# Alternating two halves of the staging buffer for projected rows between the engine that fills it and the table store

A Trainium2 kernel in raw Bass, reviewed for correctness before it was run.

## The reference

~~~python
import numpy as np
import jax
import jax.numpy as jnp
def _softmax(x, axis=-1):
    return jax.nn.softmax(x, axis=axis)
def _gelu(x):
    return jax.nn.gelu(x, approximate=True)
def _silu(x):
    return jax.nn.silu(x)
def _sigmoid(x):
    return jax.nn.sigmoid(x)
def _layernorm(x, axis=-1, eps=1e-05):
    m = jnp.mean(x, axis=axis, keepdims=True)
    v = jnp.var(x, axis=axis, keepdims=True)
    return (x - m) / jnp.sqrt(v + eps)
def _scatter_add(tgt, idx, src, axis=0):
    return tgt.at[idx].add(src)
def _segment_sum(src, seg, n):
    return jax.ops.segment_sum(src, seg, n)
kernel_name = 'mk_gnn_preln_d2_gnn_r16_b16f2f'
def setup_inputs(seed: int=0):
    np.random.seed(seed)
    _w = jnp.asarray
    def _rec_inputs():
        import jax
        import jax.numpy as jnp
        _gk = jax.random.key(seed)
        x = -0.0003713 + 1 * jax.random.normal(jax.random.fold_in(_gk, 1), (6250, 256), jnp.float32)
        src = jax.random.randint(jax.random.fold_in(_gk, 2), (100000,), 0, 6250, jnp.int32)
        dst = jax.random.randint(jax.random.fold_in(_gk, 3), (100000,), 0, 6250, jnp.int32)
        _o = jnp.argsort(dst, stable=True)
        src = src[_o]
        dst = dst[_o]
        return (x, src, dst)
    x, src, dst = _rec_inputs()
    def _L0_gnn_setup():
        import jax, jax.numpy as jnp
        import numpy as np
        N_NODES = 3125
        N_EDGES = 50000
        HIDDEN = 256
        K_HOP = 3
        key = jax.random.key(seed)
        k1, k2, k3, k4 = jax.random.split(key, 4)
        x = jax.random.normal(k1, (N_NODES, HIDDEN), dtype=jnp.float32)
        W = jax.random.normal(k2, (K_HOP, HIDDEN, HIDDEN), dtype=jnp.float32) / jnp.sqrt(HIDDEN).astype(jnp.float32)
        b = jnp.zeros((K_HOP, HIDDEN), dtype=jnp.float32)
        src = jax.random.randint(k3, (N_EDGES,), 0, N_NODES, dtype=jnp.int32)
        dst = jax.random.randint(k4, (N_EDGES,), 0, N_NODES, dtype=jnp.int32)
        return {'x': x, 'W': W, 'b': b, 'src': src, 'dst': dst}
    _L0_gnn_all = _L0_gnn_setup()
    _L0_gnn_in = {k: v for k, v in _L0_gnn_all.items() if k in ('W', 'b')}
    del _L0_gnn_all
    def _L1_gnn_setup():
        import jax, jax.numpy as jnp
        import numpy as np
        N, E = (3125, 50000)
        H, C_IN, C_HID, C_OUT = (4, 256, 64, 64)
        NEG_SLOPE = 0.2
        def leaky_relu(x, s=NEG_SLOPE):
            return jnp.where(x >= 0, x, s * x)
        def gat_conv(x, src, dst, W, att_src, att_dst, bias, n_nodes):
            Hh, Cc = (att_src.shape[1], att_src.shape[2])
            h = (x @ W).reshape(n_nodes, Hh, Cc)
            a_src = (h * att_src).sum(-1)
            a_dst = (h * att_dst).sum(-1)
            alpha = leaky_relu(a_src[src] + a_dst[dst])
            m = jax.ops.segment_max(alpha, dst, num_segments=n_nodes)
            e = jnp.exp(alpha - m[dst])
            denom = jax.ops.segment_sum(e, dst, num_segments=n_nodes)
            w = e / jnp.clip(denom, 1e-16)[dst]
            out = jax.ops.segment_sum(w[:, :, None] * h[src], dst, num_segments=n_nodes)
            return out.reshape(n_nodes, Hh * Cc) + bias
        key = jax.random.key(seed)
        ks = jax.random.split(key, 10)
        glorot = lambda k, shp: jax.random.normal(k, shp, jnp.float32) * np.sqrt(2.0 / (shp[0] + shp[-1]))
        return {'x': jax.random.normal(ks[0], (N, C_IN), jnp.float32), 'edge_index': jax.random.randint(ks[1], (2, E), 0, N, jnp.int32), 'W1': glorot(ks[2], (C_IN, H * C_HID)), 'att_src1': glorot(ks[3], (1, H, C_HID)), 'att_dst1': glorot(ks[4], (1, H, C_HID)), 'b1': jnp.zeros((H * C_HID,), jnp.float32), 'W2': glorot(ks[5], (H * C_HID, H * C_OUT)), 'att_src2': glorot(ks[6], (1, H, C_OUT)), 'att_dst2': glorot(ks[7], (1, H, C_OUT)), 'b2': jnp.zeros((H * C_OUT,), jnp.float32)}
    _L1_gnn_all = _L1_gnn_setup()
    _L1_gnn_in = {k: v for k, v in _L1_gnn_all.items() if k in ('W1', 'att_src1', 'att_dst1', 'b1', 'W2', 'att_src2', 'att_dst2', 'b2')}
    del _L1_gnn_all
    return {'x': x, 'src': src, 'dst': dst, 'L0_gnn_W': _L0_gnn_in['W'], 'L0_gnn_b': _L0_gnn_in['b'], 'L1_gnn_W1': _L1_gnn_in['W1'], 'L1_gnn_att_src1': _L1_gnn_in['att_src1'], 'L1_gnn_att_dst1': _L1_gnn_in['att_dst1'], 'L1_gnn_b1': _L1_gnn_in['b1'], 'L1_gnn_W2': _L1_gnn_in['W2'], 'L1_gnn_att_src2': _L1_gnn_in['att_src2'], 'L1_gnn_att_dst2': _L1_gnn_in['att_dst2'], 'L1_gnn_b2': _L1_gnn_in['b2']}
def reference(x, src, dst, L0_gnn_W, L0_gnn_b, L1_gnn_W1, L1_gnn_att_src1, L1_gnn_att_dst1, L1_gnn_b1, L1_gnn_W2, L1_gnn_att_src2, L1_gnn_att_dst2, L1_gnn_b2):
    import jax
    import jax.numpy as jnp
    def _L0_gnn_ref(x, W, b, src, dst):
        import jax, jax.numpy as jnp
        import numpy as np
        N_NODES = 3125
        N_EDGES = 50000
        HIDDEN = 256
        K_HOP = 3
        N = x.shape[0]
        ones = jnp.ones(src.shape[0], dtype=x.dtype)
        out_deg = jax.ops.segment_sum(ones, src, num_segments=N)
        in_deg = jax.ops.segment_sum(ones, dst, num_segments=N)
        out_norm = jnp.clip(out_deg, 1.0, None) ** (-0.5)
        in_norm = jnp.clip(in_deg, 1.0, None) ** (-0.5)
        k_hop = W.shape[0]
        h = x
        for i in range(k_hop):
            h = h * out_norm[:, None]
            h = jax.ops.segment_sum(h[src], dst, num_segments=N)
            h = h * in_norm[:, None]
            h = h @ W[i] + b[i]
            if i < k_hop - 1:
                h = jax.nn.relu(h)
        return h
    def _L1_gnn_ref(x, edge_index, W1, att_src1, att_dst1, b1, W2, att_src2, att_dst2, b2):
        import jax, jax.numpy as jnp
        import numpy as np
        N, E = (3125, 50000)
        H, C_IN, C_HID, C_OUT = (4, 256, 64, 64)
        NEG_SLOPE = 0.2
        def leaky_relu(x, s=NEG_SLOPE):
            return jnp.where(x >= 0, x, s * x)
        def gat_conv(x, src, dst, W, att_src, att_dst, bias, n_nodes):
            Hh, Cc = (att_src.shape[1], att_src.shape[2])
            h = (x @ W).reshape(n_nodes, Hh, Cc)
            a_src = (h * att_src).sum(-1)
            a_dst = (h * att_dst).sum(-1)
            alpha = leaky_relu(a_src[src] + a_dst[dst])
            m = jax.ops.segment_max(alpha, dst, num_segments=n_nodes)
            e = jnp.exp(alpha - m[dst])
            denom = jax.ops.segment_sum(e, dst, num_segments=n_nodes)
            w = e / jnp.clip(denom, 1e-16)[dst]
            out = jax.ops.segment_sum(w[:, :, None] * h[src], dst, num_segments=n_nodes)
            return out.reshape(n_nodes, Hh * Cc) + bias
        n = x.shape[0]
        loops = jnp.arange(n, dtype=edge_index.dtype)
        src = jnp.concatenate([edge_index[0], loops])
        dst = jnp.concatenate([edge_index[1], loops])
        h1 = gat_conv(x, src, dst, W1, att_src1, att_dst1, b1, n)
        h1 = jax.nn.relu(h1)
        out = gat_conv(h1, src, dst, W2, att_src2, att_dst2, b2, n)
        return out
    edge_index = jnp.stack([src, dst])
    h = jnp.maximum(_layernorm(x, axis=-1), 0.0)
    x = x + _L0_gnn_ref(h, L0_gnn_W, L0_gnn_b, src, dst)
    h = jnp.maximum(_layernorm(x, axis=-1), 0.0)
    x = x + _L1_gnn_ref(h, edge_index, L1_gnn_W1, L1_gnn_att_src1, L1_gnn_att_dst1, L1_gnn_b1, L1_gnn_W2, L1_gnn_att_src2, L1_gnn_att_dst2, L1_gnn_b2)
    return x
_drawn_inputs = setup_inputs
def setup_inputs(seed=0):
    import zlib
    import numpy as np
    out = dict(_drawn_inputs(seed))
    spreads = {'L0_gnn_b': (0.0, 0.1), 'L1_gnn_b1': (0.0, 0.1), 'L1_gnn_b2': (0.0, 0.1)}
    factors = {'L1_gnn_att_dst1': 165.991, 'L1_gnn_att_src2': 22.502, 'L1_gnn_att_dst2': 110.337}
    for name, (base, spread) in spreads.items():
        noise = np.random.default_rng([zlib.crc32(name.encode()), seed]).standard_normal(out[name].shape)
        drawn = base * np.exp(spread * noise) if base else spread * noise
        out[name] = jnp.asarray(drawn.astype(out[name].dtype))
    for name, factor in factors.items():
        out[name] = (out[name] * factor).astype(out[name].dtype)
    return out
~~~

## The kernel before

This version passed the check below.

Parts that the change does not touch are left out, as marked.

~~~python
import concourse.bass as bass
from concourse import mybir
from contextlib import ExitStack
F32 = mybir.dt.float32
BF16 = mybir.dt.bfloat16
I32 = mybir.dt.int32
ALU = mybir.AluOpType
ACT = mybir.ActivationFunctionType
AX = mybir.AxisListType
P = 128
N = 6250
E = 100000
C = 256
H = 4
CH = C // H
HOPS = 3
LAYERS = 2
NT = -(-N // P)
NFULL = N // P
NREST = N - NFULL * P
EC = -(-E // P)
EPAD = EC * P - E
G = 16
GB = 4
NG = -(-(EC + NT - 1) // G)
NG += -NG % GB
S = NG * G
Q = G // 4
SB = -(-(S + 2 * G + 4) // P)
SX = SB * P
OUTSIDE = 50 * P
BIG = 1e30
EPS = 1e-5
SLOPE = 0.2
AW = C + 2 * H
TW = C + H
PW = C + 2 * H
RING = GB * G
U = 32
UH = U // 2
AHEAD = 3
OHR = 4
LW = 3 * 2 * H
TB = 7
NI = NT // TB
XB = 4
HB = 17
NH = EC // (2 * HB)
DVEC = 2 * CH
CR = U
assert EC % (2 * HB) == 0 and NT % TB == 0 and S % U == 0 and  S >= EC + NT - 1
def gnn(nc, x, src, dst, gw, gb, w1, as1, ad1, b1, w2, as2, ad2, b2, out):
    ctx = ExitStack()
    with ctx:
        def sb(name, shape, dt=F32):
            return ctx.enter_context(nc.sbuf_tensor(name, shape, dt))
        def sem(name):
            return ctx.enter_context(nc.semaphore(name))
        def dram(name, shape, dt=F32):
            return nc.dram_tensor(name, shape, dt, kind="Internal").ap()
# ... lines 61 to 80 left out
        ones = sb("ones", [P, P])
        zrow = sb("zrow", [P, AW])
        onorm = sb("onorm", [P, NT])
        inorm = sb("inorm", [P, NT])
# ... lines 85 to 89 left out
        wc = sb("wc", [P, 2 * C])
        wcat = sb("wcat", [P, 2 * PW])
        bias = sb("bias", [P, C])
        att = sb("att", [P, 2 * C])
        nb = sb("nb", [P, 2 * C])
        aT = sb("aT", [P, 2 * C])
        tmp = sb("tmp", [P, 2 * C])
        tv = sb("tv", [P, NT * 2 * H])
        tvb = sb("tvb", [P, NT * LW], BF16)
        ohT_room = sb("ohT_room", [P, SX])
# ... lines 100 to 119 left out
        cin = sb("cin", [H * G, 2])
        cw = sb("cw", [1, H * G])
        dw = sb("dw", [1, H * G])
        co = sb("co", [1, H * G])
        do = sb("do", [1, H * G])
        rlast = sb("rlast", [1, GB])
        nxt = sb("nxt", [1, H])
        sm4 = sb("sm4", [1, 4 * H + 1])
        lf = sb("lf", [1, H])
        resc = sb("resc", [P, H])
        es = sb("es", [P, NT * H])
        rs = sb("rs", [P, NT * H])
        main = [ctx.enter_context(nc.psum_tensor(f"main{i}", [P, 512], F32)) for i in range(4)]
        pso = [ctx.enter_context(nc.psum_tensor(f"pso{i}", [P, 512], F32)) for i in range(2)]
        psad = ctx.enter_context(nc.psum_tensor("psad", [P, 512], F32))
        psb = ctx.enter_context(nc.psum_tensor("psb", [P, 512], F32))
        ring3 = ring[:, :].rearrange("p (s w) -> p s w", w=AW)
        acc3 = acc[:, :].rearrange("p (t w) -> p t w", w=AW)
        xr = ring[:, 0:NT * C].rearrange("p (t c) -> p t c", c=C)
        xa = acc[:, 0:NT * C].rearrange("p (t c) -> p t c", c=C)
        x1_in = oh[:, 0:XB * TB * C].rearrange("p (b t c) -> p b t c", b=XB, c=C)
        stage = oh[:, 0:2 * TB * AW].rearrange("p (b t w) -> p b t w", b=2, w=AW)
        stat3 = stat[:, :].rearrange("p (t k) -> p t k", k=2)
        tv3 = tv[:, :].rearrange("p (t k) -> p t k", k=2 * H)
        es3 = es[:, :].rearrange("p (t h) -> p t h", h=H)
        rs3 = rs[:, :].rearrange("p (t h) -> p t h", h=H)
        ad3 = ad[:, :].rearrange("p (b g k) -> p b g k", b=2, k=LW)
        def hg(ap):
            return ap.rearrange("p (h g) -> p h g", h=H)
        def logits_of(b):
            return (ad3[:, b % 2, :, 0:H].rearrange("p g h -> p h g"), ad3[:, b % 2, :, H:2 * H].rearrange("p g h -> p h g"))
        def slot(b):
            return ring3[:, b * G:(b + 1) * G, :]
        lin = ring[:, 0:EC].bitcast(I32)
        lo_i = ring[:, EC:2 * EC].bitcast(I32)
        hi_i = ring[:, 2 * EC:3 * EC].bitcast(I32)
        lo_b = ring[:, 3 * EC:3 * EC + EC // 2].bitcast(BF16)
        hi_b = ring[:, 3 * EC + EC // 2:4 * EC].bitcast(BF16)
        dlin = ring[:, 4 * EC:5 * EC].bitcast(I32)
        dlin_f = ring[:, 5 * EC:6 * EC]
        sgn = ring[:, 6 * EC:7 * EC]
        o_lo, o_hi = 7 * EC, 7 * EC + HB * P
        oh_lo = ring[:, o_lo:o_hi].bitcast(BF16).rearrange("p (b k n) -> p b k n", b=2, n=P)
# ... lines 163 to 188 left out
        o_c += 8 * SB + P + 2
        assert o_c <= RING * AW
        srow = oh[:, 0:SX].bitcast(I32)
        drow = oh[:, SX:2 * SX].bitcast(I32)
        key = oh[:, 2 * SX:2 * SX + SB * (P + 2)].rearrange("p (b e) -> p b e", e=P + 2)
        o_k = 2 * SX + SB * (P + 2)
        srowf = oh[:, o_k:o_k + SX]
        dl = oh[:, o_k + SX:o_k + 2 * SX]
        sfr = oh[:, o_k + 2 * SX:o_k + 3 * SX]
        assert o_k + 3 * SX <= RING * P
        efr = ohT_room[:, :]
# ... lines 200 to 203 left out
        def b3(ap):
            return ap.rearrange("p (b e) -> p b e", e=P)
        def bc(ap, shape):
            return ap.to_broadcast(shape)
# ... lines 208 to 237 left out
        acc_clear = sem("acc_clear")
        table_stored = sem("table_stored")
        gathered = [sem(f"gathered{j}") for j in range(U)]
        idx_in = [sem(f"idx_in{j}") for j in range(GB)]
# ... lines 242 to 254 left out
        proj_read = sem("proj_read")
        staged = sem("staged")
        mid_ready = sem("mid_ready")
        back_in = sem("back_in")
# ... lines 259 to 274 left out
        expo_ready = sem("expo_ready")
        lf_done = sem("lf_done")
        e_ready = sem("e_ready")
        factor_ready = sem("factor_ready")
        weighted_v = sem("weighted_v")
        weighted_a = sem("weighted_a")
        self_ready = sem("self_ready")
        nself = sem("nself")
        def tile_number(value):
            return nc.s_assert_within(value, 0, NT - 1, skip_runtime_bounds_check_because="clamped on the chip before it is packed")
        ONES_COL = C
        FLAG_INCS = 16 * (2 * H + 3)
        LEAD = 3
        MARKS = GB * 26
        HALF = 2 * P
        def oh_base(k):
            return k * (S + AHEAD)
        QT = (NG + 2) * Q + 2
        QL = QT + 1
        TURN_AT = (2, 6, 10, 13)
        LOGITS_AT = [max(j // 2, j - 3) for j in range(G)]
        def rows_of(tab, i, width):
            return tab.rearrange("(t p) c -> p t c", p=P)[:, bass.ds(i * TB, TB), 0:width]
        block = ctx.enter_context(nc.Block())
        @block.sync
        def _(sp):
            sp.dma_start(src_pad.rearrange("a b -> (a b)")[0:E].rearrange("(k f) -> k f", k=16),
                         src.rearrange("(k f) -> k f", k=16)).then_inc(edges_in, 16)
            sp.dma_start(dst_pad.rearrange("a b -> (a b)")[0:E].rearrange("(k f) -> k f", k=16),
                         dst.rearrange("(k f) -> k f", k=16)).then_inc(edges_in, 16)
            for q in range(7):
                sp.dma_start(xa[:, q * TB:min((q + 1) * TB, NFULL), :],
                             x[q * TB * P:min((q + 1) * TB, NFULL) * P, :].rearrange("(t p) c -> p t c", p=P)
                             ).then_inc(x_in, 16)
            sp.wait_ge(pads_set, 2)
            sp.dma_start(xa[0:NREST, NFULL, :], x[NFULL * P:N, :]).then_inc(x_in, 16)
            sp.dma_start(src_pad[EC - 1:EC, P - EPAD:P], padi[0:1, 0:EPAD]).then_inc(pads_out, 16)
            sp.dma_start(dst_pad[EC - 1:EC, P - EPAD:P], padi[0:1, 0:EPAD]).then_inc(pads_out, 16)
            sp.dma_start(keys[0:1, 0:1], strayf[0:1, 0:1]).then_inc(pads_out, 16)
            sp.dma_start(keys[0:1, SX * P + 1:SX * P + 2], strayf[0:1, 1:2]).then_inc(pads_out, 16)
            sp.wait_ge(edges_in, 32)
            sp.wait_ge(pads_out, 64)
            sp.dma_start(lin, src_pad.rearrange("a b -> (a b)").rearrange("(p f) -> p f", p=P)).then_inc(lin_in, 16)
            sp.wait_ge(lin_in, 16)
            sp.dma_start(dlin, dst_pad.rearrange("a b -> (a b)").rearrange("(p f) -> p f", p=P)).then_inc(lin_in, 16)
            sp.wait_ge(chunks_ready, 2)
            sp.dma_start(keys[0:1, 1:1 + SX * P].rearrange("o (b p e) -> (o p) b e", p=P, e=P),
                         key[:, :, 1:P + 1]).then_inc(key_out, 16)
            with nc.allow_non_contiguous_dma(reason="one element of each step"):
                sp.dma_start(tile_of.rearrange("o (b p) -> (o p) b", p=P), tsc).then_inc(tiles_out, 16)
                sp.wait_ge(key_out, 16)
                kv = keys[0:1, 0:SX * P].rearrange("o (b p e) -> (o p) b e", p=P, e=P)
                sp.dma_start(key[:, :, 0:1], kv[:, :, 0:1]).then_inc(key_edge, 16)
                kn = keys[0:1, 2:SX * P + 2].rearrange("o (b p e) -> (o p) b e", p=P, e=P)
                sp.dma_start(key[:, :, P + 1:P + 2], kn[:, :, P - 1:P]).then_inc(key_edge, 16)
                sp.wait_ge(tiles_out, 16)
                sp.dma_start(trow[0:1, :], tile_of).then_inc(tiles_in, 16)
                sp.wait_ge(flags_ready, 1)
                sp.dma_start(start_rows.rearrange("(b p) e -> p b e", p=P), b3(sfr)).then_inc(flags_out, 16)
                sp.dma_start(end_rows.rearrange("(b p) e -> p b e", p=P), b3(efr)).then_inc(flags_out, 16)
                sp.dma_start(start_any.rearrange("o (b p) -> (o p) b", p=P), sany).then_inc(flags_out, 16)
                sp.dma_start(end_any.rearrange("o (b p) -> (o p) b", p=P), eany).then_inc(flags_out, 16)
            for q in range(NI):
                sp.wait_ge(ln_rows, TB * (q + 1))
                sp.dma_start(conv_tab[0].rearrange("(t p) c -> p t c", p=P)[:, q * TB:(q + 1) * TB, :],
                             xa[:, q * TB:(q + 1) * TB, :]).then_inc(table_stored, 16)
            def store_stage(table, width, m):
                with nc.sync.Fori(0, NI) as i:
                    sp.wait_ge(staged, 2 + m * NT + i * TB + TB)
                    sp.dma_start(rows_of(table, i, width), stage[:, 0, :, 0:width]).then_inc(table_stored, 16)
            def fetch_idx(b, col, width):
                sp.dma_start(idx[:, b * G:b * G + width], sidx[:, bass.ds(col, width)]).then_inc(idx_in[b], 16)
            for k in range(HOPS):
                if k:
                    sp.wait_ge(staged, 2 + k * NT)
                sp.dma_start(wc[:, :].rearrange("p (b n) -> p b n", b=2),
                             gw[k].rearrange("(b p) n -> p b n", p=P)).then_inc(w_in, 16)
                sp.dma_start(bias[:, :], gb[k:k + 1, :].to_broadcast([P, C])).then_inc(w_in, 16)
                if k == 0:
                    sp.wait_ge(steps_ready, 1)
                with nc.sync.Fori(0, S // U) as i:
                    for b in range(2):
                        sp.wait_ge(products_done, k * S + i * U + (b + 1) * UH)
                        fetch_idx(b, i * U + b * UH, UH)
                if k < HOPS - 1:
                    store_stage(conv_tab[k + 1], C, k)
                else:
                    sp.wait_ge(added, 4 + HOPS * S)
                    for q in range(NI):
                        a, b = q * TB, min((q + 1) * TB, NFULL)
                        sp.dma_start(xr[:, a:b, :], x[a * P:b * P, :].rearrange("(t p) c -> p t c", p=P)
                                     ).then_inc(back_in, 16)
                        if q == 0:
                            sp.dma_start(xr[0:NREST, NFULL, :], x[NFULL * P:N, :]).then_inc(rest_in, 16)
                        sp.wait_ge(back_in, 16 * (q + 1))
                    with nc.sync.Fori(0, NI) as i:
                        sp.wait_ge(mid_ready, i * TB + TB)
                        sp.dma_start(rows_of(x1_tab, i, C), acc3[:, bass.ds(i * TB, TB), 0:C]).then_inc(stored, 16)
            def load_weights(l):
                w, s_, d_ = ((w1, as1, ad1), (w2, as2, ad2))[l]
                if l:
                    sp.wait_ge(projected, 2 + (HOPS + l) * NT)
                    sp.wait_ge(wcat_ready, l)
                sp.dma_start(wcat[:, :].rearrange("p (b n) -> p b n", b=2)[:, :, 0:C],
                             w.rearrange("(b p) n -> p b n", p=P)).then_inc(w_in, 16)
                sp.dma_start(att[:, 0:C], s_.rearrange("o h c -> o (h c)").to_broadcast([P, C])).then_inc(w_in, 16)
                sp.dma_start(att[:, C:2 * C], d_.rearrange("o h c -> o (h c)").to_broadcast([P, C])).then_inc(w_in, 16)
            load_weights(0)
            for l in range(LAYERS):
                store_stage(attn_tab[l], TW, HOPS - 1 + l)
                sp.wait_ge(mid_ready, (l + 1) * NT)
                sp.dma_start(bias[:, :], (b1, b2)[l].rearrange("(o c) -> o c", o=1).to_broadcast([P, C])).then_inc(w_in, 16)
                if l == 0:
                    sp.wait_ge(flags_out, 64)
                def fetch_group(it, b, last=False):
                    sp.wait_ge(expo_ready, it * GB + (l * (NG + 1) + b + 1))
                    g0 = (it * GB + b) * G
                    if not last:
                        fetch_idx(b, g0, G)
                    for h in range(H):
                        sp.dma_start(sfl[h * G:(h + 1) * G, b * P:(b + 1) * P],
                                     start_rows[bass.ds(g0, G), :]).then_inc(flags_in[b], 16)
                        sp.dma_start(efl[h * G:(h + 1) * G, b * P:(b + 1) * P],
                                     end_rows[bass.ds(g0, G), :]).then_inc(flags_in[b], 16)
                    o = b * H * G
                    for to, of, at in ((hg(rsf[0:1, o:o + H * G])[:, :, 1:G], start_any, g0),
                                       (hg(ref[0:1, o:o + H * G])[:, :, 0:G - 1], end_any, g0 + 1)):
                        sp.dma_start(to, of[0:1, bass.ds(at, G - 1)].rearrange("o (h g) -> o h g", h=1)
                                     .to_broadcast([1, H, G - 1])).then_inc(flags_in[b], 16)
                    sp.dma_start(rlast[0:1, b:b + 1], start_any[0:1, bass.ds(g0 + G - 1, 1)]).then_inc(flags_in[b], 16)
                with nc.sync.Fori(0, NG // GB) as it:
# ... lines 406 to 413 left out
                def rows_back(q):
                    sp.dma_start(xr[:, q * TB:(q + 1) * TB, :],
                                 attn_tab[l].rearrange("(t p) c -> p t c", p=P)[:, q * TB:(q + 1) * TB, 0:C]
                                 ).then_inc(back_in, 16)
                if l < LAYERS - 1:
# ... lines 419 to 441 left out
            sp.wait_ge(stored, 16 * (2 * NI + 1))
            sp.wait_ge(table_stored, 16 * NI * (HOPS + LAYERS))
        @block.gpsimd
        def _(pool):
# ... lines 446 to 475 left out
            def clear_first():
                pool.wait_ge(table_stored, 16 * NI)
                with nc.gpsimd.Fori(0, NT) as i:
                    pool.nop(nofuse=True)
                    nc.gpsimd.tensor_copy(acc[:, bass.ds(i * AW, AW)], zrow[:, :]).then_inc(acc_clear, 1)
            def clear(m):
                with nc.gpsimd.Fori(0, NT) as i:
                    pool.wait_ge(nb_ready, m * NT + i + 1)
                    pool.nop(nofuse=True)
                    nc.gpsimd.tensor_copy(acc[:, bass.ds(i * AW, AW)], zrow[:, :]).then_inc(acc_clear, 1)
            def gather_conv(k):
                pool.wait_ge(table_stored, 16 * NI * (k + 1))
                with nc.gpsimd.Fori(0, S // U) as i:
                    for j in range(U):
# ... lines 490 to 496 left out
            def gather_attn(l):
                pool.wait_ge(table_stored, 16 * NI * (HOPS + l + 1))
                with nc.gpsimd.Fori(0, NG // GB) as i:
                    for j in range(GB * G):
# ... lines 501 to 504 left out
                        pool.nop(nofuse=True)
                        pool.indirect_dma_start(ring3[:, j, 0:TW], None, attn_tab[l],
                                                bass.IndirectOffsetOnAxis(ap=idx[:, j:j + 1], axis=0)
                                                ).then_inc(group_in[j // G], 16)
# ... lines 509 to 532 left out
        def _(act):
            chain = [0]
            def link(ins):
                chain[0] += 1
                ins.then_inc(act_chain, 1)
                act.wait_ge(act_chain, chain[0])
            act.wait_ge(consts, 1)
            nc.scalar.copy(t1[:, 1:2], ones[:, 0:1]).then_inc(staged, 2)
            act.wait_ge(dlin_ready, 1)
            for t in range(NT):
                link(nc.scalar.activation(sgn, dlin_f, ACT.Sign, scale=-1.0, bias=thr[:, t:t + 1],
                                          accum_out=cnt[:, t:t + 1]))
            nc.scalar.copy(t1[:, 0:1], cnt[:, 0:1]).then_inc(counts_ready, 1)
            def root(dst_, n):
                act.wait_ge(norm_in, n)
                nc.scalar.activation(dst_, dst_, ACT.Sqrt).then_inc(norm_sq, 1)
            root(rstd[:, :], 1)
            root(onorm[:, :], 2)
            act.wait_ge(norm_ready, 1)
            for t in range(NT):
                nc.scalar.activation(xa[:, t, :], xa[:, t, :], ACT.Relu, scale=rstd[:, t:t + 1],
                                     bias=nbias[:, t:t + 1]).then_inc(ln_rows, 1)
            def feed_sums(k, t, j):
                act.wait_ge(rows_T, CR + k * NT + t + (0 if j == 0 else -1))
                nc.scalar.activation(nb[:, (j % 2) * C:(j % 2 + 1) * C], acc[:, bass.ds(t * AW, C)], ACT.Copy
                                     ).then_inc(nb_ready, 1)
            for k in range(HOPS - 1):
                if k == 0:
                    root(inorm[:, :], 3)
                def tiles(i, last):
                    act.wait_ge(table_stored, 16 * (NI * (k + 1)) + i * 16)
                    for j in range(TB):
                        if not (last and j + 2 >= TB):
                            feed_sums(k, i * TB + j + 2, (j + 2) % TB)
                        act.wait_ge(proj_read, 2 + k * NT + i * TB + j + 1)
                        nc.scalar.activation(stage[:, 0, j, 0:C], tmp[:, (j % 2) * C:(j % 2 + 1) * C], ACT.Relu,
                                             scale=onorm[:, bass.ds(i * TB + j, 1)]).then_inc(staged, 1)
                act.wait_ge(added, 4 + (k + 1) * S)
                for j in range(2):
                    feed_sums(k, j, j)
                with nc.scalar.Fori(0, NI - 1) as i:
                    tiles(i, False)
                tiles(NI - 1, True)
            act.wait_ge(added, 4 + HOPS * S)
            with nc.scalar.Fori(0, NI) as i:
                for j in range(TB):
                    feed_sums(HOPS - 1, i * TB + j, j)
            root(rstd[:, :], 4)
            act.wait_ge(norm_ready, 2)
            def feed(m, ready, scaled):
                with nc.scalar.Fori(0, NI) as i:
                    for j in range(TB):
                        t = i * TB + j
                        act.wait_ge(ready[0], ready[1] + t + 1)
                        act.wait_ge(rows_T, CR + m * NT + t + (0 if j == 0 else -1))
                        to, a = nb[:, (j % 2) * C:(j % 2 + 1) * C], acc[:, bass.ds(t * AW, C)]
                        if scaled:
                            nc.scalar.activation(to, a, ACT.Relu, scale=rstd[:, bass.ds(t, 1)],
                                                 bias=nbias[:, bass.ds(t, 1)]).then_inc(nb_ready, 1)
                        else:
                            nc.scalar.activation(to, a, ACT.Relu).then_inc(nb_ready, 1)
            feed(HOPS, (mid_ready, 0), True)
            for l in range(LAYERS):
                def copy_quad(n, qq):
                    act.wait_ge(ohT_done, n + (l * QT + 1))
                    act.wait_ge(logits_done, n + (l * (NG + 2) * Q + 1))
                    nc.scalar.copy(ohT[:, (qq % 2) * 4 * P:(qq % 2 + 1) * 4 * P], pso[qq % 2][:, :]
                                   ).then_inc(ohT_copied, 1)
                def copy_logits(g, b):
                    act.wait_ge(logits_done, g * Q + (2 + qb + Q))
                    nc.scalar.copy(ad[:, b % 2 * LW * G:(b % 2 + 1) * LW * G], psad[:, 0:LW * G]
                                   ).then_inc(ad_ready, 1)
                def square_quad(col, at):
                    for k in range(4):
                        sq = nc.scalar.activation(oh[:, (at + k) * P:(at + k + 1) * P], iota[:, :], ACT.Square,
                                                  scale=-1.0, bias=dloc[:, col(k)])
                    sq.then_inc(squares_ready, 1)
                def onehot_quad(at, c):
                    act.wait_ge(squares_ready, c)
                    o4 = oh[:, at * P:(at + 4) * P]
                    nc.scalar.activation(o4, o4, ACT.Relu, scale=-1.0, bias=ones[:, 0:1]).then_inc(quads_ready, 1)
                def exponentials(g, b):
                    act.wait_ge(expo_ready, g + (GB + l * (NG + 1) + 1))
                    nc.scalar.activation(slot(b)[:, :, C:C + H].rearrange("p g h -> p h g"),
                                         hg(dd[:, 0:H * G]), ACT.Exp).then_inc(e_ready, 1)
                    nc.scalar.activation(eself[:, :], dd[:, H * G:2 * H * G], ACT.Exp).then_inc(e_ready, 1)
                    act.wait_ge(lf_done, g + (l * (NG + 1) + 1))
                    nc.scalar.activation(resc[:, :], psb[:, HALF + 4:HALF + 4 + H], ACT.Exp).then_inc(factor_ready, 1)
                def weigh(b, k):
                    for h in range(DVEC // CH, H):
                        r = ring3[:, b * G + k, h * CH:(h + 1) * CH]
                        nc.scalar.activation(r, r, ACT.Copy, scale=ring3[:, b * G + k, C + h:C + h + 1]
                                             ).then_inc(weighted_a, 1)
                act.wait_ge(table_stored, 16 * NI * (HOPS + l + 1))
                act.wait_ge(proj_read, 2 + (HOPS + l + 1) * NT)
                qb = l * (NG + 2) * Q
                for q in range(2 * Q + 3):
# ... lines 630 to 637 left out
                with nc.scalar.Fori(0, NG // GB) as it:
                    for b in range(GB):
                        g = it * GB + b
                        act.wait_ge(e_ready, it * GB * 2 + 2 * (l * (NG + 1) + b + 1))
                        for k in range(LEAD - 1):
                            weigh(b, k)
# ... lines 644 to 660 left out
        def _(pe):
# ... lines 662 to 667 left out
            nc.tensor.matmul(psb[:, 0:2], ident[:, :], ident[:, 0:2], start=True, stop=True).then_inc(projected, 2)
            def hist(first, end):
                with nc.tensor.Fori(first, end) as i:
                    for b in range(2):
# ... lines 672 to 677 left out
            pe.wait_ge(counts_ready, 1)
            nc.tensor.matmul(main[0][:, 0:NT], ones[:, :], cnt, start=True, stop=True).then_inc(counts_sum, 1)
            hist(NH // 2, NH)
            nc.tensor.matmul(psad[:, 0:NT], zero_b, zero_b[:, 0:NT], start=False, stop=True,
                             skip_group_check=True).then_inc(hist_done, 1)
            n = 0
            for tabl, w in ((srowf, 1), (dl, 1), (efr, 2)):
                pe.wait_ge(rowsf_ready, w)
                for b in range(SB):
                    if n >= 4:
                        pe.wait_ge(rowsT_read, n - 3)
                    nc.tensor.transpose(main[n % 4][:, 0:P], b3(tabl)[:, b, :], ident[:, :]).then_inc(rowsT_done, 1)
                    n += 1
            def conv(k):
                with nc.tensor.Fori(0, S // U) as i:
                    for j in range(U):
# ... lines 694 to 696 left out
                        nc.tensor.matmul(main[j % 4][:, 0:C + 1], oh[:, (j % OHR) * P:(j % OHR + 1) * P],
                                         ring3[:, j, 0:C + 1], start=True, stop=True).then_inc(products_done, 1)
            def project(m, weights, width):
                def turn(i, j):
                    pe.wait_ge(nb_ready, m * NT + i * TB + j + 1)
# ... lines 702 to 819 left out
        def _(dve):
# ... lines 821 to 906 left out
            for n in range(2 * SB):
                dve.wait_ge(rowsT_done, n + 1)
                to = sidx if n < SB else dloc
                b = n % SB
                nc.vector.tensor_copy(to[:, b * P:(b + 1) * P], main[n % 4][:, 0:P]).then_inc(rowsT_read, 1)
            for n in range(2 * SB, 3 * SB):
                dve.wait_ge(rowsT_done, n + 1)
                b = n % SB
                nc.vector.tensor_copy(endt[:, b * P:(b + 1) * P], main[n % 4][:, 0:P]).then_inc(rowsT_read, 1)
            link(nc.vector.tensor_scalar(efr, efr, -BIG, None, ALU.mult))
            link(nc.vector.tensor_reduce(sany, b3(sfr), AX.X, ALU.min))
# ... lines 918 to 930 left out
            def onehot(col, at):
                return nc.vector.tensor_scalar(oh[:, at * P:(at + 1) * P], iota[:, :], dloc[:, col], None,
                                               ALU.is_equal).then_inc(onehots, 1)
            def accumulate(t, k, width, s):
                dve.wait_ge(products_done, CR + s + 1)
                dve.wait_ge(added, 4 + s)
                a = acc[:, bass.ds(t * AW, width)]
                nc.vector.tensor_tensor(a, a, main[k][:, 0:width], ALU.add).then_inc(added, 1)
            def conv(k):
                dve.wait_ge(table_stored, 16 * NI * (k + 1))
                if k:
                    dve.wait_ge(onehots, oh_base(k))
# ... lines 943 to 982 left out
            for k in range(HOPS):
# ... lines 984 to 991 left out
                if k < HOPS - 1:
                    def epilogue(i, j):
                        dve.wait_ge(staged, k * NT + i * TB + j + (2 if j == 0 else 1))
                        with_norm_and_bias(tmp[:, (j % 2) * C:(j % 2 + 1) * C], i, j).then_inc(proj_read, 1)
                    project(k, epilogue)
                else:
                    def epilogue(i, j):
# ... lines 999 to 1001 left out
                        t = i * TB + j
                        a = acc[:, bass.ds(t * AW, C)]
                        dve.wait_ge(proj_read, 2 + k * NT + t)
                        with_norm_and_bias(tmp[:, 0:C], i, j).then_inc(proj_read, 1)
                        dve.wait_ge(proj_read, 2 + k * NT + t + 1)
                        nc.vector.tensor_tensor(tmp[:, C:2 * C], tmp[:, 0:C], ring[:, bass.ds(t * C, C)], ALU.add
                                                ).then_inc(dve_chain, 1)
                        dve.wait_ge(dve_chain, chain[0] + 4 * t + 1)
                        dve.nop(nofuse=True)
                        nc.vector.bn_stats(bnst[:, 0:6], tmp[:, C:2 * C]).then_inc(dve_chain, 1)
                        nc.vector.tensor_copy(a, tmp[:, C:2 * C]).then_inc(mid_ready, 1)
                        dve.wait_ge(dve_chain, chain[0] + 4 * t + 2)
                        dve.nop(nofuse=True)
# ... lines 1015 to 1022 left out
            def logit_columns(l):
                dve.wait_ge(w_in, 32 * HOPS + 64 * l + 48)
                for b in range(2):
                    for a in range(2):
                        link(nc.vector.tensor_tensor(tmp[:, 0:C], wcat[:, b * PW:b * PW + C], att[:, a * C:(a + 1) * C],
                                                     ALU.mult))
                        red = nc.vector.tensor_reduce(wcat[:, b * PW + C + a * H:b * PW + C + (a + 1) * H],
                                                      tmp[:, 0:C].rearrange("p (h c) -> p h c", h=H), AX.X, ALU.add)
                        if a + b < 2:
                            link(red)
                red.then_inc(wcat_ready, 1)
                dve.wait_ge(wcat_ready, l + 1)
            def normalise(l):
                base = chain[0]
                chain[0] += 2 * NI
                def part(i, p):
                    a = acc[:, bass.ds(i * TB * AW, TB * AW)].rearrange("p (t w) -> p t w", w=AW)[:, :, 0:C]
                    if p == 0:
                        dve.wait_ge(self_ready, l * NT + i * TB + TB)
                        own = ring[:, bass.ds(i * TB * C, TB * C)].rearrange("p (t c) -> p t c", c=C)
                        nc.vector.tensor_tensor(a, a, own, ALU.add).then_inc(dve_chain, 1)
                    if p == 1:
                        dve.wait_ge(dve_chain, i * 2 + (base + 1))
                        a4 = a.rearrange("p t (h c) -> p t h c", h=H)
                        r4 = rs[:, bass.ds(i * TB * H, TB * H)].rearrange("p (t h o) -> p t h o", h=H, o=1)
                        nc.vector.tensor_tensor(a4, a4, r4.to_broadcast([P, TB, H, CH]), ALU.mult
                                                ).then_inc(dve_chain, 1)
                    if p == 2:
                        dve.wait_ge(dve_chain, i * 2 + (base + 2))
                        nc.vector.tensor_tensor(a, a, bias[:, :].rearrange("p (o c) -> p o c", o=1)
                                                .to_broadcast([P, TB, C]), ALU.add).then_inc(mid_ready, TB)
                return part
            for l in range(LAYERS):
                logit_columns(l)
                def epilogue(i, j):
                    t = i * TB + j
                    if j == 0:
                        dve.wait_ge(table_stored, 16 * NI * (HOPS + l) + i * 16)
                    nc.vector.tensor_copy(stage[:, 0, j, 0:PW], main[j % 2][:, 0:PW]).then_inc(staged, 1)
                    dve.wait_ge(staged, 2 + (HOPS - 1 + l) * NT + t + 1)
                    nc.vector.tensor_copy(tv[:, bass.ds(t * 2 * H, 2 * H)], stage[:, 0, j, C:PW]
                                          ).then_inc(proj_read, 1)
                if l:
                    project(HOPS + l, epilogue, normalise(l - 1))
                else:
                    project(HOPS, epilogue)
                dve.wait_ge(proj_read, 2 + (HOPS + l + 1) * NT)
                part = [tvb[:, :].rearrange("p (t m k) -> p t m k", m=3, k=2 * H)[:, :, m, :] for m in range(3)]
                link(nc.vector.tensor_copy(part[0], tv3))
                link(nc.vector.tensor_tensor(tv3, tv3, part[0], ALU.subtract))
                link(nc.vector.tensor_copy(part[1], tv3))
                link(nc.vector.tensor_tensor(tv3, tv3, part[1], ALU.subtract))
                nc.vector.tensor_copy(part[2], tv3).then_inc(parts_ready, 1)
                dve.wait_ge(parts_ready, l + 1)
                dve.wait_ge(table_stored, 16 * NI * (HOPS + l + 1))
                dve.wait_ge(acc_clear, NT * (HOPS + l + 1))
                for b in range(GB):
                    o = b * H * G
                    link(nc.vector.memset(hg(rsf[0:1, o:o + H * G])[:, :, 0:1], -BIG))
                    link(nc.vector.memset(hg(ref[0:1, o:o + H * G])[:, :, G - 1:G], -BIG))
                link(nc.vector.memset(hg(dw[0:1, :])[:, :, G - 1:G], -BIG))
                link(nc.vector.memset(hg(cw[0:1, :])[:, :, 0:1], 0.0))
                mark_base, marks = chain[0], [0]
                def mark(ins):
                    marks[0] += 1
                    ins.then_inc(dve_chain, 1)
                    return marks[0]
                def after(m):
                    dve.wait_ge(dve_chain, mark_base + m)
                def logits_part(i, b, c):
# ... lines 1093 to 1107 left out
                    after(m2)
                    return mark(nc.vector.scalar_tensor_tensor(out=lself[:, :], in0=t2[:, :], scalar=SLOPE,
                                                               in1=t2[:, :], op0=ALU.mult, op1=ALU.max))
                def rows_part(b, c):
# ... lines 1112 to 1265 left out
_INS = ['x', 'src', 'dst', 'L0_gnn_W', 'L0_gnn_b', 'L1_gnn_W1', 'L1_gnn_att_src1', 'L1_gnn_att_dst1', 'L1_gnn_b1',
        'L1_gnn_W2', 'L1_gnn_att_src2', 'L1_gnn_att_dst2', 'L1_gnn_b2']
def kernel(**inputs):
# ... lines 1269 to 1274 left out
    for name in _INS:
        a = _np.ascontiguousarray(inputs[name])
        arrays[f"in_{name}_dram"] = a
        args.append(nc.dram_tensor(f"in_{name}_dram", a.shape, _mybir.dt.from_np(a.dtype), kind="ExternalInput").ap())
    args.append(nc.dram_tensor("out_0_dram", (N, C), _mybir.dt.float32, kind="ExternalOutput").ap())
# ... lines 1280 to 1283 left out
~~~

## The change

Projected rows used to be staged in one block of `oh`, so a block of seven tiles could not be filled until the store of the previous block had landed. The staging now alternates between two halves chosen by `i & 1`, and the fill waits only for the store issued two trips earlier. The SP queue waits for its own previous store before issuing the next, so counts on `table_stored` still identify particular stores. The fill and the HBM store of neighbouring trips can then overlap in the hops and in both attention layers.

~~~diff
--- before.py
+++ after.py
@@ -137,9 +137,8 @@
         acc3 = acc[:, :].rearrange("p (t w) -> p t w", w=AW)
         xr = ring[:, 0:NT * C].rearrange("p (t c) -> p t c", c=C)
         xa = acc[:, 0:NT * C].rearrange("p (t c) -> p t c", c=C)
         x1_in = oh[:, 0:XB * TB * C].rearrange("p (b t c) -> p b t c", b=XB, c=C)
-        stage = oh[:, 0:2 * TB * AW].rearrange("p (b t w) -> p b t w", b=2, w=AW)
         stat3 = stat[:, :].rearrange("p (t k) -> p t k", k=2)
         tv3 = tv[:, :].rearrange("p (t k) -> p t k", k=2 * H)
         es3 = es[:, :].rearrange("p (t h) -> p t h", h=H)
         rs3 = rs[:, :].rearrange("p (t h) -> p t h", h=H)
@@ -292,8 +291,10 @@
         QT = (NG + 2) * Q + 2
         QL = QT + 1
         TURN_AT = (2, 6, 10, 13)
         LOGITS_AT = [max(j // 2, j - 3) for j in range(G)]
+        def staged_rows(i, j, width, first=0):
+            return oh[:, bass.ds((i & 1) * TB * AW + (j * AW + first), width)]
         def rows_of(tab, i, width):
             return tab.rearrange("(t p) c -> p t c", p=P)[:, bass.ds(i * TB, TB), 0:width]
         block = ctx.enter_context(nc.Block())
         @block.sync
@@ -337,12 +338,14 @@
             for q in range(NI):
                 sp.wait_ge(ln_rows, TB * (q + 1))
                 sp.dma_start(conv_tab[0].rearrange("(t p) c -> p t c", p=P)[:, q * TB:(q + 1) * TB, :],
                              xa[:, q * TB:(q + 1) * TB, :]).then_inc(table_stored, 16)
-            def store_stage(table, width, m):
+            def store_stage(table, width, m, before):
                 with nc.sync.Fori(0, NI) as i:
                     sp.wait_ge(staged, 2 + m * NT + i * TB + TB)
-                    sp.dma_start(rows_of(table, i, width), stage[:, 0, :, 0:width]).then_inc(table_stored, 16)
+                    sp.wait_ge(table_stored, 16 * NI * before + i * 16)
+                    rows = oh[:, bass.ds((i & 1) * TB * AW, TB * AW)].rearrange("p (t w) -> p t w", w=AW)
+                    sp.dma_start(rows_of(table, i, width), rows[:, :, 0:width]).then_inc(table_stored, 16)
             def fetch_idx(b, col, width):
                 sp.dma_start(idx[:, b * G:b * G + width], sidx[:, bass.ds(col, width)]).then_inc(idx_in[b], 16)
             for k in range(HOPS):
                 if k:
@@ -356,9 +359,9 @@
                     for b in range(2):
                         sp.wait_ge(products_done, k * S + i * U + (b + 1) * UH)
                         fetch_idx(b, i * U + b * UH, UH)
                 if k < HOPS - 1:
-                    store_stage(conv_tab[k + 1], C, k)
+                    store_stage(conv_tab[k + 1], C, k, k + 1)
                 else:
                     sp.wait_ge(added, 4 + HOPS * S)
                     for q in range(NI):
                         a, b = q * TB, min((q + 1) * TB, NFULL)
@@ -380,9 +383,9 @@
                 sp.dma_start(att[:, 0:C], s_.rearrange("o h c -> o (h c)").to_broadcast([P, C])).then_inc(w_in, 16)
                 sp.dma_start(att[:, C:2 * C], d_.rearrange("o h c -> o (h c)").to_broadcast([P, C])).then_inc(w_in, 16)
             load_weights(0)
             for l in range(LAYERS):
-                store_stage(attn_tab[l], TW, HOPS - 1 + l)
+                store_stage(attn_tab[l], TW, HOPS - 1 + l, HOPS + l)
                 sp.wait_ge(mid_ready, (l + 1) * NT)
                 sp.dma_start(bias[:, :], (b1, b2)[l].rearrange("(o c) -> o c", o=1).to_broadcast([P, C])).then_inc(w_in, 16)
                 if l == 0:
                     sp.wait_ge(flags_out, 64)
@@ -559,14 +562,14 @@
             for k in range(HOPS - 1):
                 if k == 0:
                     root(inorm[:, :], 3)
                 def tiles(i, last):
-                    act.wait_ge(table_stored, 16 * (NI * (k + 1)) + i * 16)
+                    act.wait_ge(table_stored, i * 16 + (16 * (NI * (k + 1)) - 16))
                     for j in range(TB):
                         if not (last and j + 2 >= TB):
                             feed_sums(k, i * TB + j + 2, (j + 2) % TB)
                         act.wait_ge(proj_read, 2 + k * NT + i * TB + j + 1)
-                        nc.scalar.activation(stage[:, 0, j, 0:C], tmp[:, (j % 2) * C:(j % 2 + 1) * C], ACT.Relu,
+                        nc.scalar.activation(staged_rows(i, j, C), tmp[:, (j % 2) * C:(j % 2 + 1) * C], ACT.Relu,
                                              scale=onorm[:, bass.ds(i * TB + j, 1)]).then_inc(staged, 1)
                 act.wait_ge(added, 4 + (k + 1) * S)
                 for j in range(2):
                     feed_sums(k, j, j)
@@ -1056,12 +1059,12 @@
                 logit_columns(l)
                 def epilogue(i, j):
                     t = i * TB + j
                     if j == 0:
-                        dve.wait_ge(table_stored, 16 * NI * (HOPS + l) + i * 16)
-                    nc.vector.tensor_copy(stage[:, 0, j, 0:PW], main[j % 2][:, 0:PW]).then_inc(staged, 1)
+                        dve.wait_ge(table_stored, i * 16 + (16 * NI * (HOPS + l) - 16))
+                    nc.vector.tensor_copy(staged_rows(i, j, PW), main[j % 2][:, 0:PW]).then_inc(staged, 1)
                     dve.wait_ge(staged, 2 + (HOPS - 1 + l) * NT + t + 1)
-                    nc.vector.tensor_copy(tv[:, bass.ds(t * 2 * H, 2 * H)], stage[:, 0, j, C:PW]
+                    nc.vector.tensor_copy(tv[:, bass.ds(t * 2 * H, 2 * H)], staged_rows(i, j, 2 * H, C)
                                           ).then_inc(proj_read, 1)
                 if l:
                     project(HOPS + l, epilogue, normalise(l - 1))
                 else:
~~~

## The check

The check is the build for the chip, then a run in the instruction-level simulator with its race detector on. The run must end, and the outputs must be finite and agree with the reference within bounds. The ways it can end:

A. it passes
B. a data race: two accesses to the same memory (SBUF, PSUM or DRAM) that nothing orders, a PSUM bank conflict among them
C. a semaphore race: a wait that different increments can meet, or an increment or clear that is not ordered with a wait and can change what the wait sees
D. deadlock or hang: instructions wait on each other for ever, whether the build finds the cycle, the simulator stops, or the run times out
E. NaN or inf turns up in an output or on the way
F. wrong values: finite, but they differ from the reference by more than the check allows
G. a read of memory that was never written or still holds another tile's data, or an access out of bounds
H. the build refuses the kernel: no space, an operand or instruction that the hardware rules do not allow, or a check of the builder such as low-precision accumulation
I. the chip stops the program with an error

## The review, before the run

Constants: NT = 49, TB = 7, NI = 7, AW = 264, S = 832, SX = 896. `oh` is addressed up to RING*P = 8192 columns.

**Reuse of a half inside one table.** Trip i writes half `i & 1`, last read by store i-2. With B = 16*NI*before, the writer waits for B + 16(i-1), which means stores 0..i-2 have landed. SP issues store i-1 only after `sp.wait_ge(table_stored, 16 * NI * before + i * 16)` passed on its own trip, so increments of store i-1 cannot stand in for store i-2. Safe.

**Reuse between tables.** NI is odd, so trip 6 of one table and trip 0 of the next both use half 0, and trip 0 waits only for B-16. That wait alone would admit the last store still in flight, so other lines must close the gap.
- Hops: ACT first passes `act.wait_ge(added, 4 + (k + 1) * S)`. DVE starts those adds only after `dve.wait_ge(table_stored, 16 * NI * (k + 1))`, the full count.
- Layer 0: DVE waited for 336 itself in `conv(2)`.
- Layer 1: DVE waited for 448 itself after the layer 0 projection.

All are ordered.

**Store against fill.** SP waits for `staged` at 2 + m*NT + 7i + 7, with m = 0, 1 for the hops and 2, 3 for the layers. The `before` values 1, 2, 3, 4 equal the number of tables stored so far, and the final wait for 560 matches five tables of seven stores.

**Deadlock.** Fill i needs store i-2, and store i needs fill i and store i-1. There is no cycle, and fill 0 finds its count already reached.

**Semaphore ambiguity (least trusted).** The seven stores of `conv_tab[0]` are issued without waits on one another. At k = 0, i = 0 ACT now waits for 112-16 = 96, which any six of the seven could meet. ACT reaches this wait only after `added` >= 836, behind waits for the full 112 on DVE and Pool. All seven increments therefore precede the wait, and nothing relies on 96 for ordering. A detector that ignored this prior order could complain. The other B-16 waits fall on serialised stores.

**New columns 1848..3695 of `oh`.** During setup they hold the tail of `key` (1792..2701), `srowf` (2702..3597) and the start of `dl` (3598..4493). The PE transposes read the latter two, and DVE waits on every `rowsT_done` before the hops. `sfr` starts at 4494 and is untouched. Conv one-hots use columns 0..511. Attention one-hots come after the full `table_stored` wait on ACT. `x1_in` appears to be read only at the end, after the last staging.

**Bounds and initialisation.** The staged columns end before 1848 + 6*264 + 264 = 3696, below 8192. Attention writes 264 columns and stores 260. Hops write and store 256. No unwritten column is stored.

**Operands.** A DMA with dynamic slices on both sides already exists in the `x1_tab` store. Rearranging a dynamic slice exists in `normalise`. An activation with several register offsets and a register wait exists in `feed`. `i & 1` on a loop variable has no precedent in the visible code, so support for it and its inferred range are a small build risk. The peeled ACT trip passes the integer 6, giving half 0.

**Other buffers.** `tmp` is still guarded by the `staged` waits in the hop epilogue: j = 0 needs tile t-1 and later j need t-2. In attention the `tv` copy reads the row just staged, after the DVE wait on `staged`. `main` and `proj_read` counts are unchanged.

**Numerics.** The same values are copied and only addresses change.

Chances: A 74%, B 4%, C 11%, D 2%, E 1%, F 2%, G 1%, H 4%, I 1%.

Forecast: A.

## The result

The version passed the check.

## Which parts matter

Each of these was run through the same check:

- the change without its part at lines 563 to 563 (from `act.wait_ge(table_stored, 16 * (NI * (k + 1)) + i * 16)`) of the kernel before: passed the check

## Why

The change holds because every store is matched to a fill by count, and because the weaker fill wait at each table's first trip is backed by a full-count wait elsewhere.

**Halves within a table.** Let B be the `table_stored` count when a table's stores begin. Trip i fills half `i & 1`, which store i-2 read. The filler waits for B + 16(i-1), the total after stores 0..i-2. That total names particular stores only because SP issues one store at a time: `sp.wait_ge(table_stored, 16 * NI * before + i * 16)` precedes each store, so store i-1 cannot start until store i-2 has counted fully. Without that line (not run), two stores could be in flight on one semaphore. Early increments of the later one could then meet the count while the earlier one still reads its half. The Trainium skill's page "DMA: Bandwidth & Descriptors" describes this hazard: two DMAs in flight on one semaphore can fill each other's count.

**Table boundary.** NI is 7, so trip 6 and the next table's trip 0 both use half 0, yet trip 0 waits only for B-16. The missing 16 come from older lines. In the hops ACT first passes `act.wait_ge(added, 4 + (k + 1) * S)`. DVE makes those adds only after `dve.wait_ge(table_stored, 16 * NI * (k + 1))`. For layer 0, DVE waited for 336 in `conv(2)`. For layer 1, it waited for 448 in `dve.wait_ge(table_stored, 16 * NI * (HOPS + l + 1))` with l = 0. Had the boundary relied on the new wait alone, the fill could have raced with the last store.

**The count 96.** The seven `conv_tab[0]` stores are issued without waiting on each other, so at k = 0, i = 0 any six of them could meet ACT's wait. All seven have counted by then, by the chain just given, so no increment is pending. The full version passed with this wait. The run that kept the older wait, `act.wait_ge(table_stored, 16 * (NI * (k + 1)) + i * 16)`, passed too. There the first hop trip waits for 112 and each later fill waits for store i-1. Store i needs only fill i and store i-1, so no cycle arises. The relaxation on line 563 is therefore not needed for correctness; it only permits overlap in the hops.

**Fill before store.** SP waits for `staged` at 2 + m*NT + 7i + 7, that is, all seven tiles of trip i. The `before` values 1, 2, 3, 4 are the tables already stored. A value one too high would have SP wait for stores it has not yet issued and hang; one too low could be met before the previous store landed, and stores could then be in flight together (neither run).

**New columns.** The second half covers columns 1848..3695 of `oh`. Setup kept the tail of `key`, `srowf` and the start of `dl` there. `sp.wait_ge(key_out, 16)` and the `rowsT_done` waits close the readers that are visible. `sfr` begins at column 4494. Conv one-hots use columns 0..511, as before.

**What the evidence leaves open.** The runs do not show which ordering the detector needed at each place. The first-trip waits in the attention layers and the SP wait were not removed in any run. Some readers of `oh`, and the waits on the two `key_edge` DMAs that write into `key`, are in lines left out. No time was measured, so the gain from overlap is unknown.

## On a chip

A simulator pass does not show how long the stores take on a chip or whether the two halves really overlap; nothing shown measures that. The buffer reuse should carry over, because it rests on full completion counts with one store in flight at a time, which the skill's DMA page says is what shows that data has landed.

## The review in hindsight

The forecast was right. The deciding step was in "Reuse between tables": the review saw that the odd trip count puts trip 6 and the next trip 0 on the same half, that B-16 alone would not cover it, and it then found the full-count wait behind each case instead of trusting the new wait.

It ranked the 96 wait as least trusted and closed it correctly: "All seven increments therefore precede the wait". The pass agrees with that, and the 11% on a semaphore race was a fair price for not knowing how the detector treats a wait that is already satisfied.

It also tied the safety of the counts to SP's serialising wait, which is the line the scheme depends on. The remaining doubt, `i & 1` on a loop variable, was an open question about builder support and was settled by the build. No real flaw is visible.

## What to carry to other kernels

When a single staging buffer becomes two and the fill wait is relaxed by one store, check that the stores of the two halves are issued one at a time if they share the completion semaphore, or give each half its own semaphore; the skill's DMA page explains why a partial count shared by stores in flight together otherwise names no particular transfer. Check separately the boundary between loops: with an odd trip count the last and first trips use the same half, and a full-count wait must lie between them. A wait that several increments could meet passed here where every one of them was already ordered before it.
